# Bilinear field-pair interactions of gathered embeddings feeding a three-layer MLP

A Trainium2 kernel in raw Bass, and a series of changes to it. Each change is traced through the code, then its result is given.

The batch of 2048 runs as two chunks of 1024, and each chunk walks 420 items: 20 duos of fields and 400 tiles of pair weights. GpSimd gathers embedding rows into four `stage` slots and computes `w_lo`; the tensor engine transposes duos and multiplies tiles into a three-slot PSUM `ring`; the scalar engine makes `w_hi`, `emb_t` and the high parts of `cols`. The vector engine finishes `cols` or multiplies each tile into `prod`, and selector matmuls sum every four tiles into `z_ps`, which the scalar engine saves into the seven groups of `z`. An MLP of 14 steps then reuses `ring`, `prod`, `z_ps` and row 0 of `z`, and sync stores the output. All order across engines comes from semaphores; inside the chunk loop nearly all thresholds grow with the chunk number, many of them through `items_to` and `quads_to`.

## The inputs

The reference program's inputs, by name, type and shape:

~~~text
dense_ctx: float32 [2048, 16]
ids: int32 [2048, 40]
tbl_0: float32 [1000, 64]
tbl_1: float32 [12500, 64]
tbl_2: float32 [1250, 64]
tbl_3: float32 [1250, 64]
tbl_4: float32 [125000, 64]
tbl_5: float32 [12500, 64]
tbl_6: float32 [12500, 64]
tbl_7: float32 [1000, 64]
tbl_8: float32 [125000, 64]
tbl_9: float32 [12500, 64]
tbl_10: float32 [1000, 64]
tbl_11: float32 [1000, 64]
tbl_12: float32 [1000, 64]
tbl_13: float32 [125000, 64]
tbl_14: float32 [1000, 64]
tbl_15: float32 [1250, 64]
tbl_16: float32 [1250, 64]
tbl_17: float32 [12500, 64]
tbl_18: float32 [1000, 64]
tbl_19: float32 [1250, 64]
tbl_20: float32 [1000, 64]
tbl_21: float32 [1000, 64]
tbl_22: float32 [1250, 64]
tbl_23: float32 [12500, 64]
tbl_24: float32 [1250, 64]
tbl_25: float32 [12500, 64]
tbl_26: float32 [12500, 64]
tbl_27: float32 [1000, 64]
tbl_28: float32 [1250, 64]
tbl_29: float32 [1000, 64]
tbl_30: float32 [1000, 64]
tbl_31: float32 [1000, 64]
tbl_32: float32 [1000, 64]
tbl_33: float32 [1000, 64]
tbl_34: float32 [1000, 64]
tbl_35: float32 [1000, 64]
tbl_36: float32 [1000, 64]
tbl_37: float32 [1000, 64]
tbl_38: float32 [1000, 64]
tbl_39: float32 [1000, 64]
W_top1: float32 [796, 512]
b_top1: float32 [512]
W_top2: float32 [512, 256]
b_top2: float32 [256]
W_top3: float32 [256, 1]
L0_rec_param: float32 [64, 780, 64]
~~~

## The kernel

This version passes the check below.

~~~python
from contextlib import ExitStack
import concourse.bass as bass
import numpy as np
from concourse import mybir
F32 = mybir.dt.float32
F32R = mybir.dt.float32r
I32 = mybir.dt.int32
ALU = mybir.AluOpType
ACT = mybir.ActivationFunctionType
P = 128
FIELDS = 40
E = 64
B = 2048
CHUNK = 1024
CHUNKS = B // CHUNK
SUB = 512
SUBS = CHUNK // SUB
BT = CHUNK // P
DENSE = 16
H1, H2 = 512, 256
DUOS = FIELDS // 2
TILES = [(c, k) for c in range(1, FIELDS) for k in range((c + 1) // 2)]
NT = len(TILES)
FIRST = {k * k: k for k in range(DUOS)}
QUAD = 4
NQ = NT // QUAD
SLOTS = P // QUAD // 2
NG = -(-NQ // SLOTS)
DENSE_ROW = 2 * (NQ - (NG - 1) * SLOTS)
assert NT == DUOS * DUOS and NQ * QUAD == NT and DENSE_ROW + DENSE <= 32
Y = 3
PROD = 2 * QUAD
STAGE = 4
AHEAD = 2
RAW = 2
SPLIT = 2
ITEMS = [("duo", 0)]
for _t in range(NT):
    ITEMS.append(("tile", _t))
    if _t in FIRST and FIRST[_t] + 1 < DUOS:
        ITEMS.append(("duo", FIRST[_t] + 1))
NI = len(ITEMS)
STEPS = [("h1", s, m) for s in range(SUBS) for m in range(H1 // P)]
STEPS += [("h2", s, m) for s in range(SUBS) for m in range(H2 // P)]
STEPS += [("y", s, 0) for s in range(SUBS)]
MLP = len(STEPS)
def pair_index(r, c):
    return r * (2 * FIELDS - 1 - r) // 2 + c - r - 1
def fm_mlp_kernel(nc, dense_t, ids_t, tables, param_q, W1g, b1t, W2t, b2t, W3t, out):
    out_v = out.rearrange("(a n) o -> a (n o)", n=SUB)
    with ExitStack() as ctx:
        def sb(name, shape, dt=F32):
            return ctx.enter_context(nc.sbuf_tensor(name, shape, dt))
        def sem(name):
            return ctx.enter_context(nc.semaphore(name))
        ident = sb("ident", [P, P])
        sel = sb("sel", [P, SLOTS * 32])
        idx = sb("idx", [P, FIELDS, BT], I32)
        stage = sb("stage", [P, STAGE, BT, 2 * E])
        emb_t = sb("emb_t", [P, DUOS, CHUNK])
        cols = sb("cols", [P, 2, 2, CHUNK], F32R)
        raw = sb("raw", [P, RAW, QUAD * P])
        w_hi = sb("w_hi", [P, SPLIT, QUAD * P], F32R)
        w_lo = sb("w_lo", [P, SPLIT, QUAD * P], F32R)
        prod = sb("prod", [P, PROD, CHUNK])
        z = sb("z", [P, NG, CHUNK])
        W1 = sb("W1", [P, NG, H1])
        W2 = sb("W2", [P, H1 // P, H2])
        W3 = sb("W3", [P, H2 // P])
        b1 = sb("b1", [P, H1 // P])
        b2 = sb("b2", [P, H2 // P])
        h1 = prod[:, 0:4, :].rearrange("p (s a) (b n) -> p s (a b) n", s=SUBS, n=SUB)
        h2 = prod[:, 4:6, :].rearrange("p s (b n) -> p s b n", n=SUB)
        y_out = z[0:1, 0, :].rearrange("p (s n) -> p s n", n=SUB)
        ring = ctx.enter_context(nc.psum_tensor("ring", [P, Y, CHUNK], F32))
        z_ps = ctx.enter_context(nc.psum_tensor("z_ps", [P, CHUNK], F32))
        consts_loaded = sem("consts_loaded")
        consts_made = sem("consts_made")
        ident_zero = sem("ident_zero")
        sel_zero = sem("sel_zero")
        idx_loaded = sem("idx_loaded")
        gathered = [sem(f"gathered{i}") for i in range(STAGE)]
        slot_taken = sem("slot_taken")
        cols_hi = sem("cols_hi")
        raw_loaded = [sem(f"raw_loaded{i}") for i in range(RAW)]
        hi_ready = sem("hi_ready")
        lo_ready = sem("lo_ready")
        item_ready = sem("item_ready")
        item_done = sem("item_done")
        quad_summed = sem("quad_summed")
        z_saved = sem("z_saved")
        dense_loaded = sem("dense_loaded")
        mlp_ready = sem("mlp_ready")
        mlp_used = sem("mlp_used")
        stored = sem("stored")
        block = ctx.enter_context(nc.Block())
        item_at = {x: i for i, x in enumerate(ITEMS)}
        def items_to(c, kind, n):
            return c * NI + (item_at[kind, n] + 1 if n >= 0 else 0)
        def quads_to(c, q):
            return c * NQ + max(q + 1, 0)
        @block.sync
        def _(sp):
            sp.dma_start(b1[:], b1t).then_inc(consts_loaded, 16)
            sp.dma_start(b2[:], b2t).then_inc(consts_loaded, 16)
            sp.dma_start(W3[:], W3t).then_inc(consts_loaded, 16)
            sp.dma_start(W1[:], W1g).then_inc(consts_loaded, 16)
            sp.dma_start(W2[:], W2t).then_inc(consts_loaded, 16)
            with sp.Fori(0, CHUNKS) as c:
                for s in range(STAGE):
                    sp.wait_ge(gathered[s], c * (DUOS // STAGE * 2 * BT * 16))
                sp.dma_start(idx[:], ids_t[bass.ds(c, 1)].rearrange("a p f t -> (a p) f t")).then_inc(idx_loaded, 16)
                for q in range(NQ):
                    sp.wait_ge(hi_ready, quads_to(c, q - RAW))
                    sp.wait_ge(lo_ready, quads_to(c, q - RAW))
                    for h in range(2):
                        sp.dma_start(raw[E * h : E * h + E, q % RAW, :], param_q[q]).then_inc(raw_loaded[q % RAW], 16)
                sp.wait_ge(z_saved, (c + 1) * NG)
                sp.dma_start(
                    z[DENSE_ROW : DENSE_ROW + DENSE, NG - 1, :], dense_t[:, bass.ds(c * CHUNK, CHUNK)]
                ).then_inc(dense_loaded, 16)
                for s in range(SUBS):
                    sp.wait_ge(mlp_used, c * MLP + STEPS.index(("y", s, 0)) + 1)
                    sp.dma_start(out_v[bass.ds(c * SUBS + s, 1), :], y_out[:, s, :]).then_inc(stored, 16)
            sp.wait_ge(stored, 16 * CHUNKS * SUBS)
        @block.gpsimd
        def _(pool):
            pool.memset(ident[:], 0.0).then_inc(ident_zero, 1)
            pool.wait_ge(ident_zero, 1)
            pool.affine_select(
                out=ident[:], in_=ident[:], compare_op=ALU.not_equal, fill=1.0, base=0, pattern=[[-1, P]],
                channel_multiplier=1,
            ).then_inc(consts_made, 1)
            def gather(c, k):
                if k == 0:
                    pool.wait_ge(idx_loaded, (c + 1) * 16)
                pool.wait_ge(item_ready, items_to(c, "duo", k - STAGE))
                pool.sem_inc(slot_taken, 1)
                for t in range(BT):
                    for h in range(2):
                        f = 2 * k + h
                        pool.indirect_dma_start(
                            stage[:, k % STAGE, t, E * h : E * h + E], None, tables[f],
                            bass.IndirectOffsetOnAxis(ap=idx[:, f, t : t + 1], axis=0),
                        ).then_inc(gathered[k % STAGE], 16)
            def low_part(c, q):
                pool.wait_ge(hi_ready, c * NQ + q + 1)
                pool.wait_ge(item_ready, items_to(c, "tile", QUAD * (q - SPLIT) + QUAD - 1))
                pool.tensor_tensor(
                    w_lo[:, q % SPLIT, :], raw[:, q % RAW, :], w_hi[:, q % SPLIT, :], ALU.subtract
                ).then_inc(lo_ready, 1)
            with pool.Fori(0, CHUNKS) as c:
                k = 0
                for q in range(NQ):
                    while k < DUOS and (k - AHEAD) * abs(k - AHEAD) < QUAD * (q + 1):
                        gather(c, k)
                        k += 1
                    low_part(c, q)
        @block.scalar
        def _(act):
            def high_part(c, q):
                act.wait_ge(raw_loaded[q % RAW], 32 * (c * (NQ // RAW) + q // RAW + 1))
                act.wait_ge(item_ready, items_to(c, "tile", QUAD * (q - SPLIT) + QUAD - 1))
                act.activation(w_hi[:, q % SPLIT, :], raw[:, q % RAW, :], ACT.Copy).then_inc(hi_ready, 1)
            def split_cols(c, k):
                i = item_at["duo", k]
                act.wait_ge(item_ready, c * NI + i + 1)
                act.activation(emb_t[:, k, :], ring[:, i % Y, :], ACT.Copy)
                act.activation(cols[0:E, k % 2, 0, :], ring[0:E, i % Y, :], ACT.Copy)
                act.activation(cols[E:P, k % 2, 1, :], ring[E:P, i % Y, :], ACT.Copy).then_inc(cols_hi, 1)
            def save_z(c, g):
                act.wait_ge(quad_summed, quads_to(c, min(SLOTS * (g + 1), NQ) - 1))
                if g == 0:
                    act.wait_ge(stored, 16 * SUBS * c)
                act.activation(z[:, g, :], z_ps[:, :], ACT.Copy).then_inc(z_saved, 1)
            with act.Fori(0, CHUNKS) as c:
                high_part(c, 0)
                split_cols(c, 0)
                for q in range(NQ):
                    if q + 1 < NQ:
                        high_part(c, q + 1)
                    if q >= 2 and (q - 2) % SLOTS == SLOTS - 1:
                        save_z(c, (q - 2) // SLOTS)
                    for t in range(QUAD * q, QUAD * q + QUAD):
                        if t in FIRST and FIRST[t] + 1 < DUOS:
                            split_cols(c, FIRST[t] + 1)
                save_z(c, NG - 1)
                act.wait_ge(consts_loaded, 16 * 5)
                for n, (layer, s, m) in enumerate(STEPS):
                    act.wait_ge(mlp_ready, c * MLP + n + 1)
                    if layer == "h1":
                        act.activation(
                            h1[:, s, m, :], ring[:, m // 2, SUB * (m % 2) : SUB * (m % 2) + SUB], ACT.Relu,
                            bias=b1[:, m : m + 1],
                        ).then_inc(mlp_used, 1)
                    elif layer == "h2":
                        act.activation(
                            h2[:, s, m, :], ring[:, 2, SUB * m : SUB * m + SUB], ACT.Relu, bias=b2[:, m : m + 1]
                        ).then_inc(mlp_used, 1)
                    else:
                        act.activation(y_out[:, s, :], z_ps[0:1, SUB * s : SUB * s + SUB], ACT.Copy).then_inc(
                            mlp_used, 1
                        )
        @block.vector
        def _(dve):
            dve.memset(sel[:], 0.0).then_inc(sel_zero, 1)
            dve.wait_ge(sel_zero, 1)
            dve.memset(sel[0:E, 0 :: 34], 1.0).then_inc(consts_made, 1)
            dve.memset(sel[E:P, 1 :: 34], 1.0).then_inc(consts_made, 1)
            with dve.Fori(0, CHUNKS) as c:
                for i, (kind, n) in enumerate(ITEMS):
                    dve.wait_ge(item_ready, c * NI + i + 1)
                    if kind == "duo":
                        dve.wait_ge(cols_hi, c * DUOS + n + 1)
                        dve.tensor_tensor(
                            cols[E:P, n % 2, 0, :], ring[0:E, i % Y, :], cols[0:E, n % 2, 0, :], ALU.subtract
                        )
                        dve.tensor_tensor(
                            cols[0:E, n % 2, 1, :], ring[E:P, i % Y, :], cols[E:P, n % 2, 1, :], ALU.subtract
                        ).then_inc(item_done, 1)
                        continue
                    dve.wait_ge(quad_summed, quads_to(c, (n - PROD) // QUAD))
                    dve.tensor_tensor(
                        prod[:, n % PROD, :], ring[:, i % Y, :], emb_t[:, TILES[n][1], :], ALU.mult
                    ).then_inc(item_done, 1)
        @block.tensor
        def _(pe):
            pe.wait_ge(consts_made, 3)
            def slot_free(c, i):
                if i >= Y:
                    pe.wait_ge(item_done, c * NI + i - Y + 1)
            def transpose_duo(c, k):
                i = item_at["duo", k]
                pe.wait_ge(gathered[k % STAGE], 16 * 2 * BT * (c * (DUOS // STAGE) + k // STAGE + 1))
                slot_free(c, i)
                for t in range(BT):
                    mm = pe.transpose(ring[:, i % Y, P * t : P * t + P], stage[:, k % STAGE, t, :], ident[:])
                mm.then_inc(item_ready, 1)
            def multiply(c, t):
                i = item_at["tile", t]
                col, _ = TILES[t]
                q, j = divmod(t, QUAD)
                if t in FIRST:
                    pe.wait_ge(item_done, items_to(c, "duo", FIRST[t]))
                if j == 0:
                    pe.wait_ge(lo_ready, c * NQ + q + 1)
                slot_free(c, i)
                for w in (w_lo, w_hi):
                    for s in range(SUBS):
                        mm = pe.matmul(
                            ring[:, i % Y, SUB * s : SUB * s + SUB], w[:, q % SPLIT, P * j : P * j + P],
                            cols[:, col // 2 % 2, col % 2, SUB * s : SUB * s + SUB],
                            start=(w is w_lo), stop=(w is w_hi),
                        )
                mm.then_inc(item_ready, 1)
            def sum_products(c, q):
                pe.wait_ge(item_done, items_to(c, "tile", QUAD * q + QUAD - 1))
                g, slot = divmod(q, SLOTS)
                if slot == 0:
                    pe.wait_ge(z_saved, c * NG + g)
                last = slot == SLOTS - 1 or q == NQ - 1
                for s in range(SUBS):
                    for j in range(QUAD):
                        mm = pe.matmul(
                            z_ps[32 * j : 32 * j + 32, SUB * s : SUB * s + SUB], sel[:, 32 * slot : 32 * slot + 32],
                            prod[:, (QUAD * q + j) % PROD, SUB * s : SUB * s + SUB], start=(slot == 0), stop=last,
                        )
                mm.then_inc(quad_summed, 1)
            def mlp(c):
                pe.wait_ge(consts_loaded, 16 * 5)
                pe.wait_ge(z_saved, (c + 1) * NG)
                pe.wait_ge(dense_loaded, (c + 1) * 16)
                for n, (layer, s, m) in enumerate(STEPS):
                    if layer == "h1":
                        if s:
                            pe.wait_ge(mlp_used, c * MLP + STEPS.index(("h1", s - 1, m)) + 1)
                        for g in range(NG):
                            mm = pe.matmul(
                                ring[:, m // 2, SUB * (m % 2) : SUB * (m % 2) + SUB], W1[:, g, P * m : P * m + P],
                                z[:, g, SUB * s : SUB * s + SUB], start=(g == 0), stop=(g == NG - 1),
                            )
                    elif layer == "h2":
                        before = ("h2", s - 1, m) if s else ("h1", s, H1 // P - 1)
                        pe.wait_ge(mlp_used, c * MLP + STEPS.index(before) + 1)
                        for g in range(H1 // P):
                            mm = pe.matmul(
                                ring[:, 2, SUB * m : SUB * m + SUB], W2[:, g, P * m : P * m + P], h1[:, s, g, :],
                                start=(g == 0), stop=(g == H1 // P - 1),
                            )
                    else:
                        pe.wait_ge(mlp_used, c * MLP + STEPS.index(("h2", s, H2 // P - 1)) + 1)
                        for g in range(H2 // P):
                            mm = pe.matmul(
                                z_ps[0:1, SUB * s : SUB * s + SUB], W3[:, g : g + 1], h2[:, s, g, :],
                                start=(g == 0), stop=(g == H2 // P - 1),
                            )
                    mm.then_inc(mlp_ready, 1)
            with pe.Fori(0, CHUNKS) as c:
                pe.wait_ge(mlp_used, c * MLP)
                transpose_duo(c, 0)
                for q in range(NQ):
                    for t in range(QUAD * q, QUAD * q + QUAD):
                        multiply(c, t)
                        if t in FIRST and FIRST[t] + 1 < DUOS:
                            transpose_duo(c, FIRST[t] + 1)
                    if q:
                        sum_products(c, q - 1)
                sum_products(c, NQ - 1)
                mlp(c)
def kernel(**inputs):
    import concourse.bacc as bacc
    from concourse.bass_utils import run_bass_kernel_spmd
    nc = bacc.Bacc("TRN2", target_bir_lowering=False, num_devices=1)
    W = {k: np.asarray(v) for k, v in inputs.items()}
    param = W["L0_rec_param"]
    param_q = np.zeros((NQ, E, QUAD, 2, E), param.dtype)
    W1g = np.zeros((P, NG, H1), W["W_top1"].dtype)
    for t, (c, k) in enumerate(TILES):
        q, j = divmod(t, QUAD)
        g, slot = divmod(q, SLOTS)
        for h in range(2):
            r = 2 * k + h
            if r < c:
                param_q[q, :, j, h] = param[:, pair_index(r, c)]
                W1g[32 * j + 2 * slot + h, g] = W["W_top1"][pair_index(r, c)]
    W1g[DENSE_ROW : DENSE_ROW + DENSE, NG - 1] = W["W_top1"][-DENSE:]
    arrays = {
        "dense_t": np.ascontiguousarray(W["dense_ctx"].T),
        "ids_t": np.ascontiguousarray(W["ids"].reshape(CHUNKS, BT, P, FIELDS).transpose(0, 2, 3, 1)),
        "param_q": param_q.reshape(NQ, E, QUAD * P),
        "W1g": W1g,
        "b1t": np.ascontiguousarray(W["b_top1"].reshape(H1 // P, P).T),
        "W2t": np.ascontiguousarray(W["W_top2"].reshape(H1 // P, P, H2).transpose(1, 0, 2)),
        "b2t": np.ascontiguousarray(W["b_top2"].reshape(H2 // P, P).T),
        "W3t": np.ascontiguousarray(W["W_top3"].reshape(H2 // P, P).T),
    }
    for f in range(FIELDS):
        arrays[f"tbl_{f}"] = np.ascontiguousarray(W[f"tbl_{f}"])
    ap = {
        name: nc.dram_tensor(name, a.shape, mybir.dt.from_np(a.dtype), kind="ExternalInput").ap()
        for name, a in arrays.items()
    }
    out = nc.dram_tensor("out", (B, 1), F32, kind="ExternalOutput").ap()
    tables = [ap[f"tbl_{f}"] for f in range(FIELDS)]
    fm_mlp_kernel(
        nc, ap["dense_t"], ap["ids_t"], tables, ap["param_q"], ap["W1g"], ap["b1t"], ap["W2t"], ap["b2t"], ap["W3t"],
        out,
    )
    r = run_bass_kernel_spmd(nc, [arrays], core_ids=[0])
    return r.results[0]["out"]
~~~

## The check

Each version is built for the chip and then run in the instruction-level simulator with its race detector on. The run must end, and the outputs must be finite and agree with the reference within bounds. A version can fail by a data race (a PSUM bank conflict among them), a semaphore race, a deadlock, NaN or inf, wrong values, a read of memory that it has not written, or a refusal by the build. The simulator fills memory that was never written with NaN and refuses most reads of bytes that still belong to an earlier tile.

## Change 1, to the kernel above

~~~diff
--- before.py
+++ after.py
@@ -228,7 +228,7 @@
             pe.wait_ge(consts_made, 3)
             def slot_free(c, i):
                 if i >= Y:
-                    pe.wait_ge(item_done, c * NI + i - Y + 1)
+                    pe.wait_ge(item_done, items_to(c, *ITEMS[i - Y]))
             def transpose_duo(c, k):
                 i = item_at["duo", k]
                 pe.wait_ge(gathered[k % STAGE], 16 * 2 * BT * (c * (DUOS // STAGE) + k // STAGE + 1))
@@ -243,7 +243,7 @@
                 if t in FIRST:
                     pe.wait_ge(item_done, items_to(c, "duo", FIRST[t]))
                 if j == 0:
-                    pe.wait_ge(lo_ready, c * NQ + q + 1)
+                    pe.wait_ge(lo_ready, quads_to(c, q))
                 slot_free(c, i)
                 for w in (w_lo, w_hi):
                     for s in range(SUBS):
~~~

The change rewrites the `item_done` wait in `slot_free` and the `lo_ready` wait in `multiply` as calls to `items_to` and `quads_to`. Two things are to be checked: whether `items_to(c, *ITEMS[i - Y])` is reached only after the vector engine has finished item `i - Y` of chunk `c`, and whether `quads_to(c, q)` is reached only after `low_part(c, q)` has written `w_lo`.

`ITEMS` holds 20 duos and 400 tiles, 420 distinct entries, and `item_at` maps each entry back to its position. So `item_at[ITEMS[i - Y]]` is `i - 3`, its `n` is never negative, and the helper returns `c * 420 + i - 2`. The vector engine walks `ITEMS` in order and increments `item_done` once per entry, 420 per chunk. The Trainium skill's PSUM page gives its queue as strict FIFO, so that count is reached with item `i - 3` finished. For a duo the vector engine has first waited on `cols_hi`, which follows the scalar engine's reads of the same `ring` slot. Slot `i % 3` is free when the PE writes it.

In `multiply`, `q` runs from 0 to 99, so `max(q + 1, 0)` is `q + 1` and `quads_to(c, q)` is `c * 100 + q + 1`. `low_part` increments `lo_ready` once per quad, 100 per chunk, on the subtract that writes `w_lo[:, q % SPLIT, :]`. The threshold needs the subtract of quad `q` complete, and the matmuls read the slot after it.

Verdict: it passes the check.

Result: the version passed the check.

## Change 2, on top of change 1

~~~diff
--- before.py
+++ after.py
@@ -93,12 +93,15 @@
         mlp_ready = sem("mlp_ready")
         mlp_used = sem("mlp_used")
         stored = sem("stored")
+        output_left = sem("output_left")
         block = ctx.enter_context(nc.Block())
         item_at = {x: i for i, x in enumerate(ITEMS)}
         def items_to(c, kind, n):
-            return c * NI + (item_at[kind, n] + 1 if n >= 0 else 0)
+            return c * NI + (item_at[kind, n] + 1 if n >= 0 else 0) + 1
         def quads_to(c, q):
-            return c * NQ + max(q + 1, 0)
+            return c * NQ + max(q + 1, 0) + 1
+        def mlp_to(c, step):
+            return c * MLP + STEPS.index(step) + 2
         @block.sync
         def _(sp):
             sp.dma_start(b1[:], b1t).then_inc(consts_loaded, 16)
@@ -106,23 +109,24 @@
             sp.dma_start(W3[:], W3t).then_inc(consts_loaded, 16)
             sp.dma_start(W1[:], W1g).then_inc(consts_loaded, 16)
             sp.dma_start(W2[:], W2t).then_inc(consts_loaded, 16)
+            sp.sem_inc(output_left, 1)
             with sp.Fori(0, CHUNKS) as c:
-                for s in range(STAGE):
-                    sp.wait_ge(gathered[s], c * (DUOS // STAGE * 2 * BT * 16))
+                sp.wait_ge(item_ready, items_to(c, "duo", -1))
                 sp.dma_start(idx[:], ids_t[bass.ds(c, 1)].rearrange("a p f t -> (a p) f t")).then_inc(idx_loaded, 16)
                 for q in range(NQ):
                     sp.wait_ge(hi_ready, quads_to(c, q - RAW))
                     sp.wait_ge(lo_ready, quads_to(c, q - RAW))
                     for h in range(2):
                         sp.dma_start(raw[E * h : E * h + E, q % RAW, :], param_q[q]).then_inc(raw_loaded[q % RAW], 16)
-                sp.wait_ge(z_saved, (c + 1) * NG)
+                sp.wait_ge(z_saved, (c + 1) * NG + 1)
                 sp.dma_start(
                     z[DENSE_ROW : DENSE_ROW + DENSE, NG - 1, :], dense_t[:, bass.ds(c * CHUNK, CHUNK)]
                 ).then_inc(dense_loaded, 16)
                 for s in range(SUBS):
-                    sp.wait_ge(mlp_used, c * MLP + STEPS.index(("y", s, 0)) + 1)
+                    sp.wait_ge(mlp_used, mlp_to(c, ("y", s, 0)))
                     sp.dma_start(out_v[bass.ds(c * SUBS + s, 1), :], y_out[:, s, :]).then_inc(stored, 16)
-            sp.wait_ge(stored, 16 * CHUNKS * SUBS)
+                sp.wait_ge(stored, 16 * SUBS * (c + 1))
+                sp.sem_inc(output_left, 1)
         @block.gpsimd
         def _(pool):
             pool.memset(ident[:], 0.0).then_inc(ident_zero, 1)
@@ -144,11 +148,12 @@
                             bass.IndirectOffsetOnAxis(ap=idx[:, f, t : t + 1], axis=0),
                         ).then_inc(gathered[k % STAGE], 16)
             def low_part(c, q):
-                pool.wait_ge(hi_ready, c * NQ + q + 1)
+                pool.wait_ge(hi_ready, quads_to(c, q))
                 pool.wait_ge(item_ready, items_to(c, "tile", QUAD * (q - SPLIT) + QUAD - 1))
                 pool.tensor_tensor(
                     w_lo[:, q % SPLIT, :], raw[:, q % RAW, :], w_hi[:, q % SPLIT, :], ALU.subtract
                 ).then_inc(lo_ready, 1)
+            pool.sem_inc(lo_ready, 1)
             with pool.Fori(0, CHUNKS) as c:
                 k = 0
                 for q in range(NQ):
@@ -164,15 +169,18 @@
                 act.activation(w_hi[:, q % SPLIT, :], raw[:, q % RAW, :], ACT.Copy).then_inc(hi_ready, 1)
             def split_cols(c, k):
                 i = item_at["duo", k]
-                act.wait_ge(item_ready, c * NI + i + 1)
+                act.wait_ge(item_ready, items_to(c, "duo", k))
                 act.activation(emb_t[:, k, :], ring[:, i % Y, :], ACT.Copy)
                 act.activation(cols[0:E, k % 2, 0, :], ring[0:E, i % Y, :], ACT.Copy)
                 act.activation(cols[E:P, k % 2, 1, :], ring[E:P, i % Y, :], ACT.Copy).then_inc(cols_hi, 1)
             def save_z(c, g):
                 act.wait_ge(quad_summed, quads_to(c, min(SLOTS * (g + 1), NQ) - 1))
                 if g == 0:
-                    act.wait_ge(stored, 16 * SUBS * c)
+                    act.wait_ge(output_left, c + 1)
                 act.activation(z[:, g, :], z_ps[:, :], ACT.Copy).then_inc(z_saved, 1)
+            act.sem_inc(hi_ready, 1)
+            act.sem_inc(z_saved, 1)
+            act.sem_inc(mlp_used, 1)
             with act.Fori(0, CHUNKS) as c:
                 high_part(c, 0)
                 split_cols(c, 0)
@@ -207,9 +215,10 @@
             dve.wait_ge(sel_zero, 1)
             dve.memset(sel[0:E, 0 :: 34], 1.0).then_inc(consts_made, 1)
             dve.memset(sel[E:P, 1 :: 34], 1.0).then_inc(consts_made, 1)
+            dve.sem_inc(item_done, 1)
             with dve.Fori(0, CHUNKS) as c:
                 for i, (kind, n) in enumerate(ITEMS):
-                    dve.wait_ge(item_ready, c * NI + i + 1)
+                    dve.wait_ge(item_ready, items_to(c, kind, n))
                     if kind == "duo":
                         dve.wait_ge(cols_hi, c * DUOS + n + 1)
                         dve.tensor_tensor(
@@ -257,7 +266,7 @@
                 pe.wait_ge(item_done, items_to(c, "tile", QUAD * q + QUAD - 1))
                 g, slot = divmod(q, SLOTS)
                 if slot == 0:
-                    pe.wait_ge(z_saved, c * NG + g)
+                    pe.wait_ge(z_saved, c * NG + g + 1)
                 last = slot == SLOTS - 1 or q == NQ - 1
                 for s in range(SUBS):
                     for j in range(QUAD):
@@ -268,7 +277,7 @@
                 mm.then_inc(quad_summed, 1)
             def mlp(c):
                 pe.wait_ge(consts_loaded, 16 * 5)
-                pe.wait_ge(z_saved, (c + 1) * NG)
+                pe.wait_ge(z_saved, (c + 1) * NG + 1)
                 pe.wait_ge(dense_loaded, (c + 1) * 16)
                 for n, (layer, s, m) in enumerate(STEPS):
                     if layer == "h1":
@@ -288,15 +297,17 @@
                                 start=(g == 0), stop=(g == H1 // P - 1),
                             )
                     else:
-                        pe.wait_ge(mlp_used, c * MLP + STEPS.index(("h2", s, H2 // P - 1)) + 1)
+                        pe.wait_ge(mlp_used, mlp_to(c, ("h2", s, H2 // P - 1)))
                         for g in range(H2 // P):
                             mm = pe.matmul(
                                 z_ps[0:1, SUB * s : SUB * s + SUB], W3[:, g : g + 1], h2[:, s, g, :],
                                 start=(g == 0), stop=(g == H2 // P - 1),
                             )
                     mm.then_inc(mlp_ready, 1)
+            pe.sem_inc(item_ready, 1)
+            pe.sem_inc(quad_summed, 1)
             with pe.Fori(0, CHUNKS) as c:
-                pe.wait_ge(mlp_used, c * MLP)
+                pe.wait_ge(mlp_used, c * MLP + 1)
                 transpose_duo(c, 0)
                 for q in range(NQ):
                     for t in range(QUAD * q, QUAD * q + QUAD):
~~~

The change starts seven semaphores at one, adds one to many wait thresholds, replaces the `gathered` waits on sync with one on `item_ready`, and adds `output_left`. Two things are to be checked: whether the new `item_ready` wait holds the `idx` reload until the previous chunk's gathers have finished, and whether each `mlp_used` wait of the h1 and h2 steps in `mlp` implies the step it names has finished.

`items_to(c, "duo", -1)` is now `c * 420 + 1`. The PE seeds `item_ready` with one and adds one per item, so chunk 1's reload of `idx` waits for 421, every item of chunk 0. Those include 20 calls of `transpose_duo`, each behind a wait on `gathered[k % STAGE]` for the 256 counts of its 16 indirect DMAs. The gathers have finished with `idx`, so this place holds.

In `mlp`, step 0, `("h1", 0, 0)`, fills `ring[:, 0, 0:512]`, which is PSUM bank 0. The scalar engine's Relu reads that bank and then increments `mlp_used`. Step 4, `("h1", 1, 0)`, writes the same bank behind `pe.wait_ge(mlp_used, c * MLP + STEPS.index(("h1", s - 1, m)) + 1)`, which is 1 in chunk 0.

`act.sem_inc(mlp_used, 1)` supplies that 1 with no Relu done. Step 4's first matmul is therefore unordered against step 0's Relu on one bank and the same quadrants, a collision by the Trainium skill's PSUM page. The h2 wait on `before` is also one short, but h2 begins only at step 8.

Verdict: it fails with a data race.

Result: the version failed with a data race.

~~~text
PsumBankConflict: PSUM bank conflict (core 0): PE WRITE(ring) and the earlier Activation READ(ring) both use PSUM bank 0, partitions 0-31, and nothing orders them: the earlier instruction is Activation instruction #168 and engine PE is only synchronized with Activation instructions through #167. Two engines may not access one 2048-byte PSUM bank within the same 32-partition quadrant at the same time, reads included and whether or not their bytes overlap (here partitions 0-127 on Activation and 0-127 on PE): the bank is one single-ported RAM per partition and the hardware does not arbitrate. On trn2 the NEFF runs to completion and NRT reports TRAINIUM_NC_ERROR_TYPE_PSUM_COLLISION (NRT_EXEC_COMPLETED_WITH_ERR, code 1004), a colliding read can return corrupted data and a colliding Activation or DVE write is mostly dropped; measured for every pairing of a PE write, an Activation read or write and a DVE read or write in one block, clean across quadrants and across banks. Order the two with a semaphore wait, or put them on different banks. (neuron-cc's scheduler fences such pairs, in a pass concourse does not run; Tile serializes the accesses to each PSUM bank.)
[cut]
~~~

## Change 3, to the kernel above

~~~diff
--- before.py
+++ after.py
@@ -93,12 +93,15 @@
         mlp_ready = sem("mlp_ready")
         mlp_used = sem("mlp_used")
         stored = sem("stored")
+        output_left = sem("output_left")
         block = ctx.enter_context(nc.Block())
         item_at = {x: i for i, x in enumerate(ITEMS)}
         def items_to(c, kind, n):
-            return c * NI + (item_at[kind, n] + 1 if n >= 0 else 0)
+            return c * NI + (item_at[kind, n] + 1 if n >= 0 else 0) + 1
         def quads_to(c, q):
-            return c * NQ + max(q + 1, 0)
+            return c * NQ + max(q + 1, 0) + 1
+        def mlp_to(c, step):
+            return c * MLP + STEPS.index(step) + 2
         @block.sync
         def _(sp):
             sp.dma_start(b1[:], b1t).then_inc(consts_loaded, 16)
@@ -106,16 +109,16 @@
             sp.dma_start(W3[:], W3t).then_inc(consts_loaded, 16)
             sp.dma_start(W1[:], W1g).then_inc(consts_loaded, 16)
             sp.dma_start(W2[:], W2t).then_inc(consts_loaded, 16)
+            sp.sem_inc(output_left, 1)
             with sp.Fori(0, CHUNKS) as c:
-                for s in range(STAGE):
-                    sp.wait_ge(gathered[s], c * (DUOS // STAGE * 2 * BT * 16))
+                sp.wait_ge(item_ready, items_to(c, "duo", -1))
                 sp.dma_start(idx[:], ids_t[bass.ds(c, 1)].rearrange("a p f t -> (a p) f t")).then_inc(idx_loaded, 16)
                 for q in range(NQ):
                     sp.wait_ge(hi_ready, quads_to(c, q - RAW))
                     sp.wait_ge(lo_ready, quads_to(c, q - RAW))
                     for h in range(2):
                         sp.dma_start(raw[E * h : E * h + E, q % RAW, :], param_q[q]).then_inc(raw_loaded[q % RAW], 16)
-                sp.wait_ge(z_saved, (c + 1) * NG)
+                sp.wait_ge(z_saved, (c + 1) * NG + 1)
                 sp.dma_start(
                     z[DENSE_ROW : DENSE_ROW + DENSE, NG - 1, :], dense_t[:, bass.ds(c * CHUNK, CHUNK)]
                 ).then_inc(dense_loaded, 16)
@@ -149,6 +152,7 @@
                 pool.tensor_tensor(
                     w_lo[:, q % SPLIT, :], raw[:, q % RAW, :], w_hi[:, q % SPLIT, :], ALU.subtract
                 ).then_inc(lo_ready, 1)
+            pool.sem_inc(lo_ready, 1)
             with pool.Fori(0, CHUNKS) as c:
                 k = 0
                 for q in range(NQ):
@@ -164,15 +168,18 @@
                 act.activation(w_hi[:, q % SPLIT, :], raw[:, q % RAW, :], ACT.Copy).then_inc(hi_ready, 1)
             def split_cols(c, k):
                 i = item_at["duo", k]
-                act.wait_ge(item_ready, c * NI + i + 1)
+                act.wait_ge(item_ready, items_to(c, "duo", k))
                 act.activation(emb_t[:, k, :], ring[:, i % Y, :], ACT.Copy)
                 act.activation(cols[0:E, k % 2, 0, :], ring[0:E, i % Y, :], ACT.Copy)
                 act.activation(cols[E:P, k % 2, 1, :], ring[E:P, i % Y, :], ACT.Copy).then_inc(cols_hi, 1)
             def save_z(c, g):
                 act.wait_ge(quad_summed, quads_to(c, min(SLOTS * (g + 1), NQ) - 1))
                 if g == 0:
-                    act.wait_ge(stored, 16 * SUBS * c)
+                    act.wait_ge(output_left, c + 1)
                 act.activation(z[:, g, :], z_ps[:, :], ACT.Copy).then_inc(z_saved, 1)
+            act.sem_inc(hi_ready, 1)
+            act.sem_inc(z_saved, 1)
+            act.sem_inc(mlp_used, 1)
             with act.Fori(0, CHUNKS) as c:
                 high_part(c, 0)
                 split_cols(c, 0)
@@ -207,9 +214,10 @@
             dve.wait_ge(sel_zero, 1)
             dve.memset(sel[0:E, 0 :: 34], 1.0).then_inc(consts_made, 1)
             dve.memset(sel[E:P, 1 :: 34], 1.0).then_inc(consts_made, 1)
+            dve.sem_inc(item_done, 1)
             with dve.Fori(0, CHUNKS) as c:
                 for i, (kind, n) in enumerate(ITEMS):
-                    dve.wait_ge(item_ready, c * NI + i + 1)
+                    dve.wait_ge(item_ready, items_to(c, kind, n))
                     if kind == "duo":
                         dve.wait_ge(cols_hi, c * DUOS + n + 1)
                         dve.tensor_tensor(
@@ -257,7 +265,7 @@
                 pe.wait_ge(item_done, items_to(c, "tile", QUAD * q + QUAD - 1))
                 g, slot = divmod(q, SLOTS)
                 if slot == 0:
-                    pe.wait_ge(z_saved, c * NG + g)
+                    pe.wait_ge(z_saved, c * NG + g + 1)
                 last = slot == SLOTS - 1 or q == NQ - 1
                 for s in range(SUBS):
                     for j in range(QUAD):
@@ -268,7 +276,7 @@
                 mm.then_inc(quad_summed, 1)
             def mlp(c):
                 pe.wait_ge(consts_loaded, 16 * 5)
-                pe.wait_ge(z_saved, (c + 1) * NG)
+                pe.wait_ge(z_saved, (c + 1) * NG + 1)
                 pe.wait_ge(dense_loaded, (c + 1) * 16)
                 for n, (layer, s, m) in enumerate(STEPS):
                     if layer == "h1":
@@ -288,15 +296,17 @@
                                 start=(g == 0), stop=(g == H1 // P - 1),
                             )
                     else:
-                        pe.wait_ge(mlp_used, c * MLP + STEPS.index(("h2", s, H2 // P - 1)) + 1)
+                        pe.wait_ge(mlp_used, mlp_to(c, ("h2", s, H2 // P - 1)))
                         for g in range(H2 // P):
                             mm = pe.matmul(
                                 z_ps[0:1, SUB * s : SUB * s + SUB], W3[:, g : g + 1], h2[:, s, g, :],
                                 start=(g == 0), stop=(g == H2 // P - 1),
                             )
                     mm.then_inc(mlp_ready, 1)
+            pe.sem_inc(item_ready, 1)
+            pe.sem_inc(quad_summed, 1)
             with pe.Fori(0, CHUNKS) as c:
-                pe.wait_ge(mlp_used, c * MLP)
+                pe.wait_ge(mlp_used, c * MLP + 1)
                 transpose_duo(c, 0)
                 for q in range(NQ):
                     for t in range(QUAD * q, QUAD * q + QUAD):
~~~

The change starts seven semaphores at one, raises many wait thresholds by one, replaces sync's `gathered` waits, and makes `save_z` wait on `output_left`. Two things are to be checked: whether `output_left` reaches `c + 1` in every chunk in which `save_z` waits for it, and whether the waits in `low_part`, `slot_free`, `multiply` and `mlp` whose text is kept still imply the work they guard has finished.

`output_left` is raised by one line, `sp.sem_inc(output_left, 1)`, ahead of sync's loop. `save_z` with `g == 0` waits for `c + 1`: 1 in chunk 0, which is met, and 2 in chunk 1, which a total of one never meets. That would stall the scalar engine, but only after all of chunk 0's tiles.

The kept line `pe.wait_ge(lo_ready, c * NQ + q + 1)` asks for 1 at chunk 0, quad 0. `pool.sem_inc(lo_ready, 1)` supplies 1 ahead of GpSimd's loop, with no subtract done. The other wait of `multiply(0, 0)` is `item_done` at 2, the seed plus duo 0, which of GpSimd's gathers needs only gather 0, 16 DMAs. On GpSimd, `low_part(0, 0)` stands behind gathers 0 to 3, 64 indirect DMAs, because `(k - AHEAD) * abs(k - AHEAD)` gives -4, -1, 0 and 1, all below 4.

So the PE's first matmul reads `w_lo[:, 0, 0:128]` before anything has written it. The waits kept in `low_part`, `slot_free` and the h1 and h2 steps are one short too; `slot_free` first waits at item 3, and `mlp` follows every tile.

Verdict: it reads memory that it has not written, or goes out of bounds.

Result: the version read memory that it had not written, or went out of bounds.

~~~text
RuntimeError: Attempt to read data for sbuf tensor w_lo (id: 14) accessed memory that's uninitialized
~~~

## Change 4, to the kernel above

~~~diff
--- before.py
+++ after.py
@@ -135,7 +135,6 @@
                 if k == 0:
                     pool.wait_ge(idx_loaded, (c + 1) * 16)
                 pool.wait_ge(item_ready, items_to(c, "duo", k - STAGE))
-                pool.sem_inc(slot_taken, 1)
                 for t in range(BT):
                     for h in range(2):
                         f = 2 * k + h
@@ -170,8 +169,6 @@
                 act.activation(cols[E:P, k % 2, 1, :], ring[E:P, i % Y, :], ACT.Copy).then_inc(cols_hi, 1)
             def save_z(c, g):
                 act.wait_ge(quad_summed, quads_to(c, min(SLOTS * (g + 1), NQ) - 1))
-                if g == 0:
-                    act.wait_ge(stored, 16 * SUBS * c)
                 act.activation(z[:, g, :], z_ps[:, :], ACT.Copy).then_inc(z_saved, 1)
             with act.Fori(0, CHUNKS) as c:
                 high_part(c, 0)
~~~

The change removes the `slot_taken` increment from `gather` and the `stored` wait from `save_z`. Two things are to be checked: whether the write of `z[:, 0, :]` in `save_z` is ordered after the previous chunk's store has read `y_out`, and whether the `item_ready` wait in `gather` by itself keeps the indirect DMAs off a `stage` slot until `transpose_duo` has read it.

`y_out` is `z[0:1, 0, :]`, read by the two stores that sync issues at the end of chunk 0. On the same queue sync then issues chunk 1's loads. A `raw` load spans 64 partitions, so by the Trainium skill's DMA page it uses all 16 engines, and each engine's semaphore increment lands only after every earlier write from that engine, the stores' included. `high_part(1, 0)` waits for `raw_loaded[0]` at 32 * 51 = 1632: 1600 from chunk 0 plus both halves of quad 0. Quad 2's load cannot add to it early, since it waits for `hi_ready` at 101. The scalar engine passes this wait before `save_z(1, 0)`, so the stores have read `y_out` by then.

In `gather`, duo `k` from 4 up waits for `item_ready` to count duo `k - 4`, which held the same slot `k % 4`. That increment sits on the last of eight transposes, and PE matmuls complete in program order. For `k` below 4 the threshold is `c * 420`, every item of the previous chunk, duos 16 to 19 included. The slot has been read.

Verdict: it passes the check.

Result: the version passed the check.

## Change 5, to the kernel above

~~~diff
--- before.py
+++ after.py
@@ -77,7 +77,6 @@
         consts_loaded = sem("consts_loaded")
         consts_made = sem("consts_made")
         ident_zero = sem("ident_zero")
-        sel_zero = sem("sel_zero")
         idx_loaded = sem("idx_loaded")
         gathered = [sem(f"gathered{i}") for i in range(STAGE)]
         slot_taken = sem("slot_taken")
@@ -203,8 +202,8 @@
                         )
         @block.vector
         def _(dve):
-            dve.memset(sel[:], 0.0).then_inc(sel_zero, 1)
-            dve.wait_ge(sel_zero, 1)
+            dve.memset(sel[:], 0.0).then_inc(ident_zero, 1)
+            dve.wait_ge(ident_zero, 2)
             dve.memset(sel[0:E, 0 :: 34], 1.0).then_inc(consts_made, 1)
             dve.memset(sel[E:P, 1 :: 34], 1.0).then_inc(consts_made, 1)
             with dve.Fori(0, CHUNKS) as c:
~~~

The change drops `sel_zero`, so that the memset of `sel` on the vector engine and the memset of `ident` on gpsimd both increment `ident_zero`. Two things are to be checked: whether `dve.wait_ge(ident_zero, 2)` implies that the memset of `sel` has finished, and whether `pool.wait_ge(ident_zero, 1)` implies that the memset of `ident` has finished before `affine_select` uses it.

`ident_zero` now receives two increments in the whole kernel: one from GpSimd's memset of `ident`, one from the vector engine's memset of `sel`. `dve.wait_ge(ident_zero, 2)` needs both, so the memset of `sel` has finished before the two strided memsets write ones. GpSimd's memset has no wait ahead of it, so the count of 2 is always reached. This place holds.

`pool.wait_ge(ident_zero, 1)` needs only one of the two. No line orders the memsets against each other, as they run on different engines. If the vector engine finishes first, its increment raises the count to 1 and GpSimd passes with the memset of `ident` possibly still running. The wait may be met by either producer, so it no longer stands for the one that `affine_select` depends on: a semaphore race.

The Trainium skill's GPSIMD page has each Q7 core start an instruction after finishing its share of the one before, and names as stale only reads of another core's partitions. Memset and `affine_select` cover the same partitions, so that page does not show the chip's data going wrong here; the simulator's rule on semaphores is broken all the same.

Verdict: it fails with a semaphore race.

Result: the version failed with a semaphore race.

~~~text
SemaphoreRace: Pool (I-712) waits for semaphore $102 ident_zero >= 1, which can be met by Pool (I-708) (incremented it to 1) and also by DVE (I-3380) (incremented it to 2): on hardware the wait may pass after either.
~~~

## Change 6, on top of change 4

~~~diff
--- before.py
+++ after.py
@@ -69,9 +69,9 @@
         W3 = sb("W3", [P, H2 // P])
         b1 = sb("b1", [P, H1 // P])
         b2 = sb("b2", [P, H2 // P])
+        y_out = sb("y_out", [1, SUBS, SUB])
         h1 = prod[:, 0:4, :].rearrange("p (s a) (b n) -> p s (a b) n", s=SUBS, n=SUB)
         h2 = prod[:, 4:6, :].rearrange("p s (b n) -> p s b n", n=SUB)
-        y_out = z[0:1, 0, :].rearrange("p (s n) -> p s n", n=SUB)
         ring = ctx.enter_context(nc.psum_tensor("ring", [P, Y, CHUNK], F32))
         z_ps = ctx.enter_context(nc.psum_tensor("z_ps", [P, CHUNK], F32))
         consts_loaded = sem("consts_loaded")
@@ -195,13 +195,14 @@
                             h2[:, s, m, :], ring[:, 2, SUB * m : SUB * m + SUB], ACT.Relu, bias=b2[:, m : m + 1]
                         ).then_inc(mlp_used, 1)
                     else:
+                        act.wait_ge(stored, 16 * SUBS * c)
                         act.activation(y_out[:, s, :], z_ps[0:1, SUB * s : SUB * s + SUB], ACT.Copy).then_inc(
                             mlp_used, 1
                         )
         @block.vector
         def _(dve):
-            dve.memset(sel[:], 0.0).then_inc(sel_zero, 1)
-            dve.wait_ge(sel_zero, 1)
+            dve.memset(sel[:], 0.0).then_inc(ident_zero, 1)
+            dve.wait_ge(ident_zero, 2)
             dve.memset(sel[0:E, 0 :: 34], 1.0).then_inc(consts_made, 1)
             dve.memset(sel[E:P, 1 :: 34], 1.0).then_inc(consts_made, 1)
             with dve.Fori(0, CHUNKS) as c:
~~~

The change gives `y_out` its own buffer, puts a `stored` wait before its write, and makes the memset of `sel` increment `ident_zero` instead of `sel_zero`. Two things are to be checked: whether `pool.wait_ge(ident_zero, 1)` implies that the memset of `ident` has finished, and whether the `stored` wait holds each write of `y_out` until the previous chunk's stores have read it.

`ident_zero` is incremented by the memset of `ident` on GpSimd and by the memset of `sel` on the vector engine. `pool.wait_ge(ident_zero, 1)` can be met by either, so it does not imply the first: a semaphore race. It would appear only in a run.

`act.wait_ge(stored, 16 * SUBS * c)` asks for 32 in chunk 1. Two stores per chunk add 16 each, and chunk 1's first store follows the first y step, so 32 means both stores of chunk 0. This place holds.

The new allocation is `y_out = sb("y_out", [1, SUBS, SUB])`, 2 * 512 * 4 = 4096 bytes, reserved per partition although it has one row. The tensors before it take, per partition, 512 + 2048 + 1280 + 16384 + 81920 + 16384 for `ident` to `cols`, 3 * 4096 for `raw`, `w_hi` and `w_lo`, 32768 + 28672 for `prod` and `z`, and 14336 + 4096 + 32 for weights and biases: 210720. The Trainium skill's SBUF page leaves 224 - 16, about 208 KiB. About 2 KiB remain, so `y_out` does not fit and the build stops before any semaphore is exercised.

Verdict: the build refuses it.

Result: the version was refused by the build.

~~~text
AssertionError: ran out of SBUF while allocating tensor y_out (dt.float32[1, 2, 512]); need 4096B, have 2072B (base=227272, top=229344)
  line 343, in kernel: fm_mlp_kernel(
  line 72, in fm_mlp_kernel: y_out = sb("y_out", [1, SUBS, SUB])
  line 53, in sb: return ctx.enter_context(nc.sbuf_tensor(name, shape, dt))
~~~
